# A change to a kernel

A Trainium2 kernel in raw Bass. Each change is traced through the code before it is run; then its result is given, and at the end why.

## The inputs

From the reference program:

~~~python
kernel_name = 'mk_adj_preln_d2_adj_r2_8f6950'
_drawn_inputs = setup_inputs
def setup_inputs(seed: int=0):
    np.random.seed(seed)
    _w = jnp.asarray
    def _rec_inputs():
        import jax
        import jax.numpy as jnp
        _gk = jax.random.key(seed)
        x = -0.0005207 + 1.001 * jax.random.normal(jax.random.fold_in(_gk, 1), (2048, 128), jnp.float32)
        _a = jax.random.bernoulli(jax.random.fold_in(_gk, 2), 0.0078125, (2048, 2048))
        _af = _a.astype(jnp.float32)
        adj = _af
        return (x, adj)
    x, adj = _rec_inputs()
    def _L0_gnn_setup():
        import jax, jax.numpy as jnp
        import numpy as np
        N = 8192
        U = 128
        AVG_DEGREE = 32
        key = jax.random.key(seed)
        kx, ka, kw = jax.random.split(key, 3)
        x = jax.random.normal(kx, (N, U), dtype=jnp.float32)
        adj = (jax.random.uniform(ka, (N, N)) < AVG_DEGREE / N).astype(jnp.float32)
        W = jax.random.normal(kw, (U, U), dtype=jnp.float32) * 0.05
        b = jnp.zeros((U,), dtype=jnp.float32)
        return {'x': x, 'adj': adj, 'W': W, 'b': b}
    _L0_gnn_all = _L0_gnn_setup()
    _L0_gnn_in = {k: v for k, v in _L0_gnn_all.items() if k in ('W', 'b')}
    del _L0_gnn_all
    def _L1_gnn_setup():
        import jax, jax.numpy as jnp
        import numpy as np
        N_NODE = 2048
        N_FEA_IN = 128
        N_FEA_OUT = 128
        key = jax.random.key(seed)
        k_x, k_a, k_w, k_att = jax.random.split(key, 4)
        stdv_w = 1.0 / np.sqrt(N_FEA_OUT)
        stdv_a = 1.0 / np.sqrt(2 * N_FEA_OUT)
        X = jax.random.normal(k_x, (N_NODE, N_FEA_IN), dtype=jnp.float32)
        A = jax.random.uniform(k_a, (N_NODE, N_NODE), dtype=jnp.float32)
        W = jax.random.uniform(k_w, (N_FEA_IN, N_FEA_OUT), minval=-stdv_w, maxval=stdv_w, dtype=jnp.float32)
        a = jax.random.uniform(k_att, (1, 2 * N_FEA_OUT), minval=-stdv_a, maxval=stdv_a, dtype=jnp.float32)
        return {'X': X, 'A': A, 'W': W, 'a': a}
    _L1_gnn_all = _L1_gnn_setup()
    _L1_gnn_in = {k: v for k, v in _L1_gnn_all.items() if k in ('W', 'a')}
    del _L1_gnn_all
    return {'x': x, 'adj': adj, 'L0_gnn_W': _L0_gnn_in['W'], 'L0_gnn_b': _L0_gnn_in['b'], 'L1_gnn_W': _L1_gnn_in['W'], 'L1_gnn_a': _L1_gnn_in['a']}
def setup_inputs(seed=0):
    import zlib
    import numpy as np
    out = dict(_drawn_inputs(seed))
    spreads = {'L0_gnn_b': (0.0, 0.1)}
    factors = {'L1_gnn_a': 6.568}
    for name, (base, spread) in spreads.items():
        noise = np.random.default_rng([zlib.crc32(name.encode()), seed]).standard_normal(out[name].shape)
        drawn = base * np.exp(spread * noise) if base else spread * noise
        out[name] = jnp.asarray(drawn.astype(out[name].dtype))
    for name, factor in factors.items():
        out[name] = (out[name] * factor).astype(out[name].dtype)
    return out
~~~

## The kernel

This version passes the check below. Parts that the changes do not touch are left out, as marked.

~~~python
import numpy as np
import concourse.bass as bass
import concourse.mybir as mybir
FP32 = mybir.dt.float32
FP32R = mybir.dt.float32r
INT32 = mybir.dt.int32
ALU = mybir.AluOpType
ACT = mybir.ActivationFunctionType
AX = mybir.AxisListType
EPS = 1e-5
SLOPE = 0.01
NO_RANK = 1e6
FAR = 2e4
P = 128
CH = 512
# ... lines 16 to 18 left out
        self.eng, self.sem, self.n = eng, sem, 0
    def step(self, instruction):
        self.n = self.n + 1
        instruction.then_inc(self.sem, 1)
        self.eng.wait_ge(self.sem, self.n)
class Buffers:
    pass
def buffers(nc, N, F):
    b = Buffers()
    b.N, b.F, b.T, b.C = N, F, N // P, N // CH
    T = b.T
    sb = lambda name, shape, dtype=FP32: nc.alloc_sbuf_tensor(name, shape, dtype).ap()
    b.w0_sb = sb("w0_sb", [F, F])
    b.w1_sb = sb("w1_sb", [F, F])
    b.b0_sb = sb("b0_sb", [1, F])
    b.ones_sb = sb("ones_sb", [P, P])
    b.zero_sb = sb("zero_sb", [P, P])
    b.ident = sb("ident", [P, P])
    b.a_sb = sb("a_sb", [F, 2])
    b.ab_sb = sb("ab_sb", [F, 2, P])
    b.rc_sb = sb("rc_sb", [P, T, 2])
    b.cj_sb = sb("cj_sb", [P, 1])
    b.plan_sb = sb("plan_sb", [P, 2 * P + T + 2])
    b.small = [sb(f"plan{i}", [P, T]) for i in range(3)]
    b.lim_sb = sb("lim_sb", [P, 8])
    b.count_sb = sb("count_sb", [P, 2])
    b.rank_sb = sb("rank_sb", [P, T])
    b.mixed_blocks = sb("mixed_blocks", [P, 1], INT32)[0:1, :]
    b.e_sb = sb("e_sb", [P, T, 2])
# ... lines 48 to 55 stand in the diff
    b.go_fast = sb("go_fast", [P, 1], INT32)[0:1, :]
    b.at_off = -(-nc.sbuf_base // 32) * 32
    slot_bytes = 4 * N
    nc.alloc_sbuf_tensor("arena", [P, (T + 9) * N], FP32)
    b.at = lambda name, shape, offset, dtype=FP32: nc.alloc_sbuf_tensor_at(name, shape, dtype, offset=offset).ap()
    b.slot = lambda name, shape, n, part=0, dtype=FP32: b.at(
        name, shape, b.at_off + (T + n) * slot_bytes + part * 4 * CH, dtype)
    b.x_sb = b.slot("x_sb", [P, T, F], 0)
    b.psA = nc.alloc_psum_tensor("psA", [P, N], FP32).ap()
    b.psB = nc.alloc_psum_tensor("psB", [P, N], FP32).ap()
    return b
def build_fast(nc, b, x, adjT, W0, b0, W1, a1, upper, plan, outT):
    N, F, T, C = b.N, b.F, b.T, b.C
    sem = lambda name: nc.alloc_semaphore(name)
    psA, psB, ident, stat, x_sb = b.psA, b.psB, b.ident, b.stat, b.x_sb
# ... lines 71 to 90 stand in the diff
    far_sb = plan_sb[0:3, P + T + 2:2 * P + T + 2]
    tail = b.at_off + (T + 8) * 4 * N + 512
    cls_sb = b.at("cls_sb", [P, T, 2], tail)
    u_sb = b.at("u_sb", [P, T, 3], tail + 8 * T)
    w_r = b.at("w_r", [P, T, 4], tail + 20 * T, FP32R)
    none_sb = b.at("none_sb", [P, T, 2], tail + 36 * T)
    cb_sb = b.at("cb_sb", [P, P], tail + 44 * T)
    diag_sb = b.at("diag_sb", [P, P], tail + 44 * T + 4 * P)
    sum_sb = b.at("sum_sb", [2, F], tail + 44 * T + 8 * P)
    rb01_sb = b.slot("rb01_sb", [P, N], 3)
    sel_sb = b.slot("sel_sb", [P, T, P], 1)
    ut_sb = b.slot("ut_sb", [3, N], 1)
    rb_sb = b.slot("rb_sb", [P, N], 2)
    pt_sb = b.slot("pt_sb", [4, N], 4)
    zt_sb = [b.slot(f"zt{i}_sb", [P, CH], 4, part=i) for i in range(2)]
    att_sb = [b.slot(f"att{i}_sb", [P, CH], 4, part=2 + i) for i in range(2)]
    den_hi = b.slot("den_hi", [P, T, P], 5, dtype=FP32R)
    den_lo = b.slot("den_lo", [P, T, P], 6, dtype=FP32R)
    den_sb = b.slot("den_sb", [P, T, P], 6)
    yt_sb = b.slot("yt_sb", [P, N], 2)
    y_hi = b.slot("y_hi", [P, T, F], 5, dtype=FP32R)
# ... lines 112 to 118 stand in the diff
    s_var = sem("s_variance")
# ... lines 120 to 128 stand in the diff
    s_act = sem("s_swish_done")
    s_h = sem("s_normalised")
    s_hT = sem("s_transposed")
    s_hTc = sem("s_transposed_copied")
    s_xwt = sem("s_xwt_done")
    s_xwtc = sem("s_xwt_copied")
    s_rc = sem("s_scores_done")
    s_rcc = sem("s_scores_copied")
    s_xwcc = sem("s_xw_copied")
    s_rng = sem("s_range_terms")
    s_oddall = sem("s_odd_total")
    s_ends = sem("s_row_extremes")
    s_endst = sem("s_extremes_transposed")
    s_endsd = sem("s_extremes_diagonal")
    s_endsb = sem("s_extremes_broadcast")
    s_rows = sem("s_row_totals")
    s_off = sem("s_rank_offsets")
    s_taken = sem("s_columns_taken")
# ... lines 147 to 163 left out
    s_cbp = sem("s_columns_broadcast")
    s_denfree = sem("s_den_used")
    s_z = sem("s_z_ready")
    s_den = sem("s_den_ready")
    s_denhi = sem("s_den_high_ready")
    s_denlo = sem("s_den_low_ready")
    s_zt = sem("s_zt_ready")
    s_num = sem("s_num_done")
    s_ln = sem("s_ln_ready")
    s_sub = sem("s_logit_ready")
    s_att = sem("s_att_ready")
    s_attused = sem("s_att_used")
    s_y = sem("s_y_done")
    s_yc = sem("s_y_copied")
    s_yn = sem("s_y_nodes")
    s_ync = sem("s_y_nodes_split")
    s_out = sem("s_out")
# ... lines 181 to 203 stand in the diff
                               pattern=[[-1, P]], channel_multiplier=1).then_inc(s_const, 1)
# ... lines 205 to 258 stand in the diff
            dve.tensor_reduce(lim_sb[:, 0:1], row, axis=AX.X, op=ALU.max)
            chain.step(dve.tensor_reduce(lim_sb[:, 2:3], row, axis=AX.X, op=ALU.min))
            dve.tensor_scalar(lim_sb[:, 1:2], lim_sb[:, 2:3], -1.0, None, ALU.mult).then_inc(s_ends, 1)
# ... lines 262 to 268 stand in the diff
            dve.wait_ge(s_e, 2)
# ... lines 270 to 276 stand in the diff
            dve.memset(ones, 1.0)
            chain.step(dve.tensor_scalar(below, col, lim_sb[:, 7:8], None, ALU.is_lt))
            chain.step(dve.tensor_tensor(mixed, above, below, ALU.add))
            chain.step(dve.tensor_scalar(mixed, mixed, -1.0, 1.0, ALU.mult, ALU.add))
# ... lines 281 to 287 stand in the diff
            chain.step(dve.tensor_tensor(before, before, mixed, ALU.subtract))
            chain.step(dve.tensor_scalar(before, before, b.count_sb[:, 0:1], -NO_RANK, ALU.add, ALU.add))
            chain.step(dve.tensor_tensor(before, before, mixed, ALU.mult))
# ... lines 291 to 380 stand in the diff
        def _(sp):
            with sp.If(sp.value_load(b.go_fast, min_val=0, max_val=1)):
                for c in range(C):
                    sp.wait_ge(s_t, 2 * C + c + 1)
                    sp.dma_start(chunk(outT, c), chunk(out_sb, c)).then_inc(s_out, 16)
                sp.wait_ge(s_out, 16 * C)
        @block.vector
        def _(dve):
            with dve.If(dve.value_load(b.go_fast, min_val=0, max_val=1)):
                chain = Chain(dve, s_dve2)
                mixed_blocks = dve.value_load(b.mixed_blocks, min_val=0, max_val=T)
                Q = T // 4
                def select(jb):
                    dve.tensor_tensor(sel_sb, rank_at.unsqueeze(1).to_broadcast([P, T, P]),
                                      b.rank_sb.unsqueeze(2).to_broadcast([P, T, P]), ALU.is_equal).then_inc(s_sel, 1)
                def take(jb, half):
                    dve.wait_ge(s_xwc, jb + 1)
                    dve.tensor_copy(b.xwj_sb[half], psA[:, 0:F]).then_inc(s_taken, 1)
                    dve.tensor_scalar(b.cbias[half][:, 0:1], psA[:, F:F + 1], 1.0 - SLOPE, None,
                                      ALU.mult).then_inc(s_taken, 1)
                    dve.tensor_scalar(b.cbias[half][:, 1:2], psA[:, F:F + 1], SLOPE, None, ALU.mult).then_inc(s_taken, 1)
                    dve.tensor_copy(b.cj_sb, psA[:, F:F + 1]).then_inc(s_taken, 1)
                    dve.wait_ge(s_taken, 4 * jb + 4)
                    dve.tensor_scalar(diag_sb, ident, b.cj_sb, None, ALU.mult).then_inc(s_diag, 1)
# ... lines 405 to 407 left out
                def scores(jb, qd):
                    part = slice(qd * Q, (qd + 1) * Q)
# ... lines 410 to 416 left out
                    dve.tensor_tensor(den_sb[:, part], cols, rows, ALU.add).then_inc(s_z, 1)
                    dve.wait_ge(s_z, 8 * jb + 2 * qd + 1)
                    dve.scalar_tensor_tensor(den_sb[:, part], den_sb[:, part], SLOPE, den_sb[:, part],
                                             ALU.mult, ALU.max).then_inc(s_z, 1)
                def low(jb, qd):
                    part = slice(qd * Q, (qd + 1) * Q)
                    dve.wait_ge(s_denhi, 4 * jb + qd + 1)
                    dve.tensor_tensor(den_lo[:, part], den_sb[:, part], den_hi[:, part].bitcast(FP32),
                                      ALU.subtract).then_inc(s_denlo, 1)
# ... lines 426 to 435 left out
                def block(jb, half):
                    for c in range(C):
# ... lines 438 to 443 left out
                        dve.scalar_tensor_tensor(zt_sb[c % 2], chunk(rb_sb, c), b.cbias[half][:, 0:1],
                                                 chunk(rb01_sb, c), ALU.add, ALU.max).then_inc(s_zt, 1)
# ... lines 446 to 448 left out
                        dve.tensor_tensor(att_sb[c % 2], zt_sb[c % 2], chunk(psA, c),
                                          ALU.subtract).then_inc(s_sub, 1)
                        if c == 0:
                            with dve.If(mixed_blocks > jb + 1):
                                dve.tensor_scalar(b.rank_sb, b.rank_sb, -float(P), None, ALU.add).then_inc(s_rank, 1)
# ... lines 454 to 479 left out
                for c in range(C):
                    dve.wait_ge(s_rba, c + 1)
                    dve.tensor_scalar(chunk(rb01_sb, c), chunk(rb_sb, c), SLOPE, None, ALU.mult).then_inc(s_rbd, 1)
# ... lines 483 to 487 left out
                for c in range(C):
                    dve.wait_ge(s_y, c + 1)
                    dve.tensor_copy(chunk(yt_sb, c), chunk(psB, c)).then_inc(s_yc, 1)
                for c in range(C):
                    dve.wait_ge(s_yn, c + 1)
                    part = slice(c * T // C, (c + 1) * T // C)
                    chain.step(dve.tensor_copy(flat(y_hi[:, part]), chunk(psA, c)))
                    dve.tensor_tensor(flat(y_lo[:, part]), chunk(psA, c), flat(y_hi[:, part].bitcast(FP32)),
                                      ALU.subtract).then_inc(s_ync, 1)
                for c in range(C):
                    dve.wait_ge(s_prod, 2 * C + c + 1)
                    dve.tensor_copy(chunk(out_sb, c), chunk(psB, c)).then_inc(s_t, 1)
        @block.scalar
        def _(act):
            with act.If(act.value_load(b.go_fast, min_val=0, max_val=1)):
                mixed_blocks = act.value_load(b.mixed_blocks, min_val=0, max_val=T)
                Q = T // 4
                def den_exp(jb, qd):
                    part = slice(qd * Q, (qd + 1) * Q)
                    act.wait_ge(s_z, 8 * jb + 2 * qd + 2)
                    act.activation(den_sb[:, part], den_sb[:, part], ACT.Exp).then_inc(s_den, 1)
                    act.wait_ge(s_den, 4 * jb + qd + 1)
                    act.activation(den_hi[:, part], den_sb[:, part], ACT.Copy).then_inc(s_denhi, 1)
                def block(jb, half):
                    for c in range(C):
# ... lines 513 to 518 left out
                        act.activation(chunk(psA, c), chunk(psA, c), ACT.Ln, bias=b.tiny_sb).then_inc(s_ln, 1)
                        act.wait_ge(s_sub, q + 1 + C)
                        act.activation(att_sb[c % 2], att_sb[c % 2], ACT.Exp,
                                       bias=b.cbias[half][:, 1:2]).then_inc(s_att, 1)
                for c in range(C):
                    act.wait_ge(s_p, c + 1)
                    act.activation(chunk(pt_sb, c), psB[0:4, c * CH:(c + 1) * CH], ACT.Copy).then_inc(s_pc, 1)
# ... lines 526 to 528 left out
                for c in range(C):
                    act.wait_ge(s_ut, c + 1)
                    act.activation(chunk(ut_sb, c), psB[0:3, c * CH:(c + 1) * CH], ACT.Copy).then_inc(s_utc, 1)
                with act.If(mixed_blocks > 0):
                    den_exp(0, 3)
                for c in range(C):
                    act.wait_ge(s_rb, c + 1)
                    act.activation(chunk(rb_sb, c), chunk(psB, c), ACT.Copy).then_inc(s_rba, 1)
# ... lines 537 to 541 left out
        def _(pe):
            with pe.If(pe.value_load(b.go_fast, min_val=0, max_val=1)):
# ... lines 544 to 549 left out
                def select(jb):
                    pe.wait_ge(s_sel, jb + 1)
                    for t in range(T):
                        mm = pe.matmul(psA[:, 0:F + 1], sel_sb[:, t, :], xwc_sb[:, t, :], start=(t == 0), stop=(t == T - 1))
                    mm.then_inc(s_xwc, 1)
                def broadcast(jb):
                    pe.wait_ge(s_diag, jb + 1)
                    pe.matmul(psA[:, F + P:F + 2 * P], b.ones_sb, diag_sb, start=True, stop=True).then_inc(s_cbp, 1)
# ... lines 558 to 561 left out
                def block(jb, half):
                    for c in range(C):
                        pe.wait_ge(s_sub, jb * C + c + 1)
                        for k in range(T):
# ... lines 566 to 569 left out
                            mm = pe.matmul(chunk(psA, c), den_lo[:, k, :], rhs, start=False, stop=(k == T - 1))
                            if c == C - 1 and k % 4 == 3 and k < T - 1:
                                mm.then_inc(s_denfree, 1)
                        mm.then_inc(s_num, 1)
# ... lines 574 to 587 left out
                def plain_sums(c):
                    for k in range(T):
                        mm = pe.matmul(psB[0:4, c * CH:(c + 1) * CH], w_r[:, k, :], at_r[:, k, c * CH:(c + 1) * CH],
                                       start=(k == 0), stop=(k == T - 1))
                    mm.then_inc(s_p, 1)
# ... lines 593 to 606 left out
                for t in range(T):
                    mm = pe.matmul(psA[0:2, 3 * CH:3 * CH + F], cls_sb[:, t, :], xwc_sb[:, t, 0:F],
                                   start=(t == 0), stop=(t == T - 1))
                mm.then_inc(s_cls, 1)
                by_node(3)
                pe.wait_ge(s_u, 2)
                for t in range(T):
                    tr = pe.transpose(psB[0:3, t * P:(t + 1) * P], u_sb[:, t, :], ident)
                    if t % 4 == 3:
                        tr.then_inc(s_ut, 1)
                for c in range(C):
                    pe.wait_ge(s_utc, c + 1)
                    pe.matmul(chunk(psB, c), b.ab_sb[:, 1, :], chunk(xwt_sb, c), start=True, stop=False)
                    pe.matmul(chunk(psB, c), far_sb, chunk(ut_sb, c), start=False, stop=True).then_inc(s_rb, 1)
                for c in range(C):
                    pe.wait_ge(s_rba, c + 1)
                    pe.matmul(chunk(psB, c), sum_sb, ut_sb[0:2, c * CH:(c + 1) * CH], start=True, stop=False)
                with pe.Fori(0, T // 2) as i:
                    for half in range(2):
                        with pe.If(mixed_blocks > 2 * i + half):
                            block(2 * i + half, half)
                for c in range(C):
                    pe.matmul(chunk(psB, c), b.zero_sb, chunk(rb_sb, c), start=False, stop=True).then_inc(s_y, 1)
                for c in range(C):
                    pe.wait_ge(s_yc, c + 1)
                    for t in range(4 * c, 4 * c + 4):
                        tr = pe.transpose(psA[:, t * P:(t + 1) * P], yt_sb[:, t * P:(t + 1) * P], ident)
                    tr.then_inc(s_yn, 1)
# ... lines 635 to 648 stand in the diff
    at_sb = b.at("g_at_sb", [P, T, N], b.at_off)
    x_sb = b.x_sb
    h_sb = b.slot("g_h_sb", [P, T, F], 1)
    t_sb = b.slot("g_t_sb", [P, N], 2)
    cb_sb = b.slot("g_cb_sb", [P, N], 3)
    rb_sb = b.slot("g_rb_sb", [P, N], 4)
    den_sb = [b.slot(f"g_den{i}_sb", [P, T, P], 5 + i) for i in range(2)]
    dent_sb = b.slot("g_dent_sb", [P, N], 7)
    num_sb = [b.slot(f"g_num{i}_sb", [P, CH], 8, part=i) for i in range(2)]
    rec_sb = b.slot("g_rec_sb", [P, CH], 8, part=2)
    att_sb = b.slot("g_att_sb", [P, CH], 8, part=3)
    w0_sb, w1_sb, b0_sb, ones_sb, zero_sb, a_sb, ab_sb, rc_sb, cj_sb, ident, stat, xwj_sb = (
        b.w0_sb, b.w1_sb, b.b0_sb, b.ones_sb, b.zero_sb, b.a_sb, b.ab_sb, b.rc_sb, b.cj_sb, b.ident, b.stat, b.xwj_sb)
    psA, psB = b.psA, b.psB
    s_ld = sem("s_loaded")
    s_adj = sem("s_adj_loaded")
    s_var = sem("s_variance")
    s_std = sem("s_std")
    s_h = sem("s_features_ready")
    s_prod = sem("s_product_done")
    s_t = sem("s_product_copied")
    s_wh = sem("s_dense_done")
    s_act = sem("s_swish_done")
    s_hT = sem("s_transposed")
    s_hTc = sem("s_transposed_copied")
    s_xwt = sem("s_xwt_done")
    s_xwtc = sem("s_xwt_copied")
    s_rc = sem("s_scores_done")
# ... lines 677 to 689 left out
    s_ync = sem("s_y_nodes_copied")
    s_out = sem("s_out")
    s_dve = sem("s_dve_chain")
    x_d = x.rearrange("(t p) f -> p t f", p=P)
    at_d = adjT.rearrange("(t p) n -> p t n", p=P)
    with nc.Block() as block:
        @block.sync
        def _(sp):
            with sp.If(sp.value_load(b.need_general, min_val=0, max_val=1)):
                sp.dma_start(x_sb, x_d).then_inc(s_ld, 16)
                for t in range(T):
                    sp.dma_start(at_sb[:, t, :], at_d[:, t, :]).then_inc(s_adj, 16)
                for c in range(C):
                    sp.wait_ge(s_t, 2 * C + c + 1)
                    sp.dma_start(outT[:, c * CH:(c + 1) * CH], t_sb[:, c * CH:(c + 1) * CH]).then_inc(s_out, 16)
                sp.wait_ge(s_out, 16 * C)
        @block.vector
        def _(dve):
            with dve.If(dve.value_load(b.need_general, min_val=0, max_val=1)):
                chain = Chain(dve, s_dve)
                def layernorm_relu(turn):
                    mean, var, std, rstd = (stat[:, i, :] for i in range(4))
                    chain.step(dve.tensor_reduce(mean, x_sb, axis=AX.X, op=ALU.add))
                    chain.step(dve.tensor_scalar(mean, mean, 1.0 / F, None, ALU.mult))
                    chain.step(dve.tensor_tensor(x_c, x_sb, mean.unsqueeze(2).to_broadcast([P, T, F]), ALU.subtract))
                    chain.step(dve.tensor_tensor(h_sb, x_c, x_c, ALU.mult))
                    chain.step(dve.tensor_reduce(var, h_sb, axis=AX.X, op=ALU.add))
                    dve.tensor_scalar(var, var, 1.0 / F, EPS, ALU.mult, ALU.add).then_inc(s_var, 1)
                    dve.wait_ge(s_std, turn + 1)
                    chain.step(dve.reciprocal(rstd, std))
                    dve.scalar_tensor_tensor(h_sb, x_c, 0.0, rstd.unsqueeze(2).to_broadcast([P, T, F]),
                                             ALU.max, ALU.mult).then_inc(s_h, 1)
                x_c = dent_sb.rearrange("p (t f) -> p t f", f=F)
                dve.wait_ge(s_ld, 16)
                layernorm_relu(0)
                for layer in range(2):
                    for c in range(C):
                        dve.wait_ge(s_prod, layer * C + c + 1)
                        dve.tensor_copy(t_sb[:, c * CH:(c + 1) * CH], psA[:, c * CH:(c + 1) * CH]).then_inc(s_t, 1)
                dve.wait_ge(s_act, 2)
                chain.step(dve.tensor_tensor(x_sb, x_sb, h_sb, ALU.add))
                layernorm_relu(1)
                for c in range(C):
                    dve.wait_ge(s_hT, c + 1)
                    dve.tensor_copy(t_sb[:, c * CH:(c + 1) * CH], psA[:, c * CH:(c + 1) * CH]).then_inc(s_hTc, 1)
                dve.wait_ge(s_rc, 1)
                for c in range(C):
                    dve.wait_ge(s_xwt, c + 1)
                    dve.tensor_copy(t_sb[:, c * CH:(c + 1) * CH], psB[:, c * CH:(c + 1) * CH]).then_inc(s_xwtc, 1)
                dve.wait_ge(s_rc, 1)
                dve.tensor_copy(h_sb, psA.rearrange("p (t f) -> p t f", f=F)).then_inc(s_rcc, 1)
                dve.wait_ge(s_rc, 2)
                dve.tensor_copy(rc_sb, psB[:, 0:2 * T].rearrange("p (t o) -> p t o", o=2)).then_inc(s_rcc, 1)
                dve.wait_ge(s_rc, 3)
                dve.tensor_copy(cb_sb, psA).then_inc(s_rcc, 1)
                dve.wait_ge(s_rc, 4)
# ... lines 746 to 749 left out
                with dve.Fori(0, T // 2) as i:
                    for half in range(2):
# ... lines 752 to 756 left out
                        dve.scalar_tensor_tensor(den_sb[half], den_sb[half], SLOPE, den_sb[half],
                                                 ALU.mult, ALU.max).then_inc(s_z, 1)
# ... lines 759 to 764 left out
                        for c in range(C):
# ... lines 766 to 773 left out
                            dve.scalar_tensor_tensor(att_sb, num, 0.0, rec_sb,
                                                     ALU.not_equal, ALU.mult).then_inc(s_att, 1)
                chain.n = base + T * steps
                for c in range(C):
                    dve.wait_ge(s_y, c + 1)
                    dve.tensor_copy(t_sb[:, c * CH:(c + 1) * CH], psB[:, c * CH:(c + 1) * CH]).then_inc(s_yc, 1)
                for c in range(C):
                    dve.wait_ge(s_yn, c + 1)
                    dve.tensor_copy(h_sb.rearrange("p t f -> p (t f)")[:, c * CH:(c + 1) * CH],
                                    psA[:, c * CH:(c + 1) * CH]).then_inc(s_ync, 1)
# ... lines 784 to 810 left out
        def _(pe):
            with pe.If(pe.value_load(b.need_general, min_val=0, max_val=1)):
                def propagate(ps, opened):
                    with pe.Fori(0, C) as c:
                        for k in range(T):
                            mm = pe.matmul(ps[:, bass.ds(c * CH, CH)], h_sb[:, k, :], at_sb[:, k, bass.ds(c * CH, CH)],
# ... lines 817 to 822 left out
                for layer in range(2):
# ... lines 824 to 827 left out
                    for t in range(T):
                        pe.matmul(psB[:, t * F:(t + 1) * F], t_sb[:, t * P:(t + 1) * P], w0_sb, start=True, stop=False)
                        mm = pe.matmul(psB[:, t * F:(t + 1) * F], ones_sb[0:1, :], b0_sb, start=False, stop=True)
                    mm.then_inc(s_wh, 1)
                pe.wait_ge(s_h, 2)
                for t in range(T):
                    tr = pe.transpose(psA[:, t * P:(t + 1) * P], h_sb[:, t, :], ident)
# ... lines 835 to 840 left out
                for t in range(T):
                    mm = pe.matmul(psA[:, t * F:(t + 1) * F], t_sb[:, t * P:(t + 1) * P], w1_sb, start=True, stop=True)
                mm.then_inc(s_rc, 1)
                pe.wait_ge(s_xwtc, C)
                for t in range(T):
                    mm = pe.matmul(psB[:, 2 * t:2 * t + 2], t_sb[:, t * P:(t + 1) * P], a_sb, start=True, stop=True)
                mm.then_inc(s_rc, 1)
                pe.wait_ge(s_rcc, 2)
                for side, ps in ((0, psA), (1, psB)):
                    for c in range(C):
                        mm = pe.matmul(ps[:, c * CH:(c + 1) * CH], ab_sb[:, side, :], t_sb[:, c * CH:(c + 1) * CH],
# ... lines 852 to 857 left out
                with pe.Fori(0, T // 2) as i:
                    for half in range(2):
                        jb = 2 * i + half
                        pe.wait_ge(s_den, jb + 1)
                        for c in range(C):
                            q = jb * C + c
                            pe.wait_ge(s_numc, q + 1)
                            for k in range(T):
                                mm = pe.matmul(psA[:, c * CH:(c + 1) * CH], den_sb[half][:, k, :],
# ... lines 867 to 879 left out
                for t in range(T):
                    tr = pe.transpose(psA[:, t * P:(t + 1) * P], t_sb[:, t * P:(t + 1) * P], ident)
# ... lines 882 to 892 left out
def kernel(x, adj, L0_gnn_W, L0_gnn_b, L1_gnn_W, L1_gnn_a):
    import concourse.bacc as bacc
    from concourse.bass_utils import run_bass_kernel_spmd
    x, adj, W0, b0, W1, a1 = (np.asarray(v) for v in (x, adj, L0_gnn_W, L0_gnn_b, L1_gnn_W, L1_gnn_a))
    F = x.shape[1]
# ... lines 898 to 901 left out
    T = x.shape[0] // P
# ... lines 903 to 907 left out
    ], axis=1).astype(np.float32)
# ... lines 909 to 915 left out
~~~

## The check

Each version is built for the chip and then run in the instruction-level simulator with its race detector on. The run must end, and the outputs must be finite and agree with the reference within bounds. A version can fail by a data race, a semaphore race, a deadlock, NaN or inf, wrong values, a read of memory that it has not written, or a refusal by the build. The simulator fills memory that was never written with NaN and refuses most reads of bytes that still belong to an earlier tile.

## Change 1, to the kernel above

~~~diff
--- before.py
+++ after.py
@@ -48,8 +48,10 @@
     b.cbias = [sb(f"cbias{i}_sb", [P, 2]) for i in range(2)]
     b.xwj_sb = [sb(f"xwj{i}_sb", [P, F]) for i in range(2)]
     b.stat = sb("stat", [P, 4, T])
+    b.bn_sb = sb("bn_sb", [P, T, 6])
+    b.mv_sb = sb("mv_sb", [P, T, 2])
+    b.eps_sb = sb("eps_sb", [P, 1])
     b.odd_sb = sb("odd_sb", [P, T + 1])
-    b.sq_sb = sb("sq_sb", [P, T, 2])
     b.guard = sb("guard", [P, 4])
     b.tiny_sb = sb("tiny_sb", [P, 1])
     b.need_general = sb("need_general", [P, 1], INT32)[0:1, :]
@@ -71,20 +73,19 @@
     flat = lambda ap: ap.rearrange("p t f -> p (t f)")
     chunk = lambda ap, c: ap[:, c * CH:(c + 1) * CH]
     at_r = b.at("at_r", [P, T, N], b.at_off, FP32R)
-    raw = [b.slot(f"raw{i}", [P, N], 4 + i) for i in range(3)]
-    odd = [b.slot(f"odd{i}", [P, N], 7 + i) for i in range(2)]
+    at_raw = b.at("at_raw", [P, T, N], b.at_off)
+    odd = [b.slot(f"odd{i}", [P, N], 6 + i) for i in range(2)]
     hi_r = b.slot("hi_r", [P, T, F], 1, dtype=FP32R)
     lo_r = b.slot("lo_r", [P, T, F], 2, dtype=FP32R)
     t_sb = b.slot("t_sb", [P, N], 3)
-    xc0_sb = b.slot("xc0_sb", [P, T, F], 3)
     h0_sb = b.slot("h0_sb", [P, T, F], 8)
     h_sb = b.slot("h_sb", [P, T, F], 4)
-    xc_sb = b.slot("xc_sb", [P, T, F], 5)
+    h1_sb = b.slot("h1_sb", [P, T, F], 5)
     ht_sb = b.slot("ht_sb", [P, N], 6)
     xwt_sb = b.slot("xwt_sb", [P, N], 3)
-    sq_sb = b.sq_sb
     xwc_sb = b.slot("xwc_sb", [P, T, F + 1], 7)
     upper_sb, plan_sb, lim_sb = b.xwj_sb[0], b.plan_sb, b.lim_sb
+    sq_sb = b.bn_sb[:, :, 0:2]
     rank_at = plan_sb[:, 0:P]
     block_at = plan_sb[:, P:P + T]
     pair_sb = plan_sb[0:4, P + T:P + T + 2]
@@ -112,7 +113,8 @@
     y_lo = b.slot("y_lo", [P, T, F], 6, dtype=FP32R)
     out_sb = b.slot("out_sb", [P, N], 3)
     s_ld = sem("s_loaded")
-    s_raw = [sem(f"s_raw{i}_loaded") for i in range(3)]
+    s_x = [sem(f"s_x{c}_loaded") for c in range(C)]
+    s_raw = [sem(f"s_tile{t}_loaded") for t in range(T)]
     s_const = sem("s_const")
     s_ident = sem("s_identity_cleared")
     s_ab = sem("s_a_broadcast")
@@ -120,9 +122,12 @@
     s_std = sem("s_std")
     s_split = sem("s_features_split")
     s_odd = sem("s_odd_terms")
-    s_oddsum = sem("s_odd_terms_summed")
-    s_ard = sem("s_tile_by_dve")
-    s_ara = sem("s_tile_by_act")
+    s_ara = sem("s_tile_rounded")
+    s_bn = sem("s_bn_steps")
+    s_scale = sem("s_scales_ready")
+    s_ta = sem("s_product_copied_by_act")
+    s_hTa = sem("s_transposed_copied_by_act")
+    s_xwta = sem("s_xwt_copied_by_act")
     s_prod = sem("s_product_done")
     s_t = sem("s_product_copied")
     s_wh = sem("s_dense_done")
@@ -181,23 +186,24 @@
     s_dve = sem("s_dve_chain")
     s_dve2 = sem("s_dve_chain2")
     x_d = x.rearrange("(t p) f -> p t f", p=P)
-    by_act = [t % 2 == 1 for t in range(T)]
     with nc.Block() as block:
         @block.sync
         def _(sp):
-            for dst, src in ((x_sb, x_d), (b.w0_sb, W0), (b.b0_sb, b0), (b.w1_sb, W1), (b.a_sb, a1),
-                             (upper_sb, upper), (plan_sb, plan)):
-                sp.dma_start(dst, src).then_inc(s_ld, 16)
+            for c in range(C):
+                part = slice(c * T // C, (c + 1) * T // C)
+                sp.dma_start(x_sb[:, part], x_d[:, part]).then_inc(s_x[c], 16)
             for t in range(T):
-                if t >= 3:
-                    sp.wait_ge(s_odd, t - 2)
-                    sp.wait_ge(s_ara if by_act[t - 3] else s_ard, (t - 3) // 2 + 1)
-                sp.dma_start(raw[t % 3], adjT[t * P:(t + 1) * P, :]).then_inc(s_raw[t % 3], 16)
+                sp.dma_start(at_raw[:, t, :], adjT[t * P:(t + 1) * P, :]).then_inc(s_raw[t], 16)
+                if t == 1:
+                    for dst, src in ((b.w0_sb, W0), (b.b0_sb, b0), (b.w1_sb, W1), (b.a_sb, a1),
+                                     (upper_sb, upper), (plan_sb, plan)):
+                        sp.dma_start(dst, src).then_inc(s_ld, 16)
         @block.gpsimd
         def _(pool):
             pool.memset(b.ones_sb, 1.0).then_inc(s_const, 1)
             pool.memset(b.zero_sb, 0.0).then_inc(s_const, 1)
             pool.memset(b.tiny_sb, 1e-15).then_inc(s_const, 1)
+            pool.memset(b.eps_sb, EPS).then_inc(s_const, 1)
             pool.memset(ident, 0.0).then_inc(s_ident, 1)
             pool.wait_ge(s_ident, 1)
             pool.affine_select(out=ident, in_=ident, compare_op=ALU.not_equal, fill=1.0, base=0,
@@ -205,54 +211,61 @@
         @block.vector
         def _(dve):
             chain = Chain(dve, s_dve)
-            def layernorm_relu(turn, h, x_c):
-                mean, var, std, rstd = (stat[:, i, :] for i in range(4))
-                chain.step(dve.tensor_reduce(mean, x_sb, axis=AX.X, op=ALU.add))
-                chain.step(dve.tensor_scalar(mean, mean, 1.0 / F, None, ALU.mult))
-                chain.step(dve.tensor_tensor(x_c, x_sb, mean.unsqueeze(2).to_broadcast([P, T, F]), ALU.subtract))
-                chain.step(dve.tensor_tensor(h, x_c, x_c, ALU.mult))
-                chain.step(dve.tensor_reduce(var, h, axis=AX.X, op=ALU.add))
-                dve.tensor_scalar(var, var, 1.0 / F, EPS, ALU.mult, ALU.add).then_inc(s_var, 1)
+            mean, var = b.mv_sb[:, :, 0], b.mv_sb[:, :, 1]
+            std, rstd, shift = (stat[:, i, :] for i in range(3))
+            def statistics(turn, c):
+                first = (turn * C + c) * 2 * (T // C)
+                for t in range(c * T // C, (c + 1) * T // C):
+                    dve.bn_stats(b.bn_sb[:, t, :], x_sb[:, t, :]).then_inc(s_bn, 1)
+                dve.wait_ge(s_bn, first + T // C)
+                for t in range(c * T // C, (c + 1) * T // C):
+                    dve.bn_aggr(b.mv_sb[:, t, :], b.bn_sb[:, t, :]).then_inc(s_bn, 1)
+            def scales(turn):
                 dve.wait_ge(s_std, turn + 1)
                 chain.step(dve.reciprocal(rstd, std))
-                dve.scalar_tensor_tensor(h, x_c, 0.0, rstd.unsqueeze(2).to_broadcast([P, T, F]),
-                                         ALU.max, ALU.mult).then_inc(s_h, 1)
-                dve.wait_ge(s_h, turn + 1)
+                dve.scalar_tensor_tensor(shift, mean, -1.0, rstd, ALU.mult, ALU.mult).then_inc(s_scale, 1)
             def split(src, part, hi, lo):
                 chain.step(dve.tensor_copy(hi[:, part], src[:, part]))
                 dve.tensor_tensor(lo[:, part], src[:, part], hi[:, part].bitcast(FP32),
                                   ALU.subtract).then_inc(s_split, 1)
-            dve.wait_ge(s_ld, 7 * 16)
+            for c in range(C):
+                dve.wait_ge(s_x[c], 16)
+                statistics(0, c)
+            scales(0)
+            for c in range(C):
+                dve.wait_ge(s_h, c + 1)
+                split(h0_sb, slice(c * T // C, (c + 1) * T // C), hi_r, lo_r)
+            for t in range(T):
+                dve.wait_ge(s_raw[t], 16)
+                if t >= 2:
+                    dve.wait_ge(s_odd, t - 1)
+                dve.scalar_tensor_tensor(odd[t % 2], at_raw[:, t, :], 0.5, at_raw[:, t, :], ALU.is_gt,
+                                         ALU.not_equal, accum_out=b.odd_sb[:, t:t + 1]).then_inc(s_odd, 1)
+            dve.wait_ge(s_ld, 6 * 16)
             dve.tensor_copy(b.ab_sb, b.a_sb.unsqueeze(2).to_broadcast([F, 2, P])).then_inc(s_ab, 1)
-            layernorm_relu(0, h0_sb, xc0_sb)
-            split(h0_sb, slice(0, T), hi_r, lo_r)
-            dve.wait_ge(s_split, 1)
-            for t in range(T):
-                dve.wait_ge(s_raw[t % 3], 16 * (t // 3 + 1))
-                if t >= 2:
-                    dve.wait_ge(s_oddsum, t - 1)
-                dve.scalar_tensor_tensor(odd[t % 2], raw[t % 3], 1.0, raw[t % 3],
-                                         ALU.subtract, ALU.mult).then_inc(s_odd, 1)
-                if not by_act[t]:
-                    dve.tensor_copy(at_r[:, t, :], raw[t % 3]).then_inc(s_ard, 1)
-            for layer in range(2):
-                for c in range(C):
-                    dve.wait_ge(s_prod, layer * C + c + 1)
+            for c in range(0, C, 2):
+                dve.wait_ge(s_prod, c + 1)
+                dve.tensor_copy(chunk(t_sb, c), chunk(psA, c)).then_inc(s_t, 1)
+            for c in range(C):
+                dve.wait_ge(s_act, c + 1)
+                split(h_sb, slice(c * T // C, (c + 1) * T // C), hi_r, lo_r)
+            for c in range(C + 1):
+                if c < C:
+                    dve.wait_ge(s_prod, C + c + 1)
                     dve.tensor_copy(chunk(t_sb, c), chunk(psA, c)).then_inc(s_t, 1)
-                if layer == 0:
-                    for c in range(C):
-                        dve.wait_ge(s_act, c + 1)
-                        split(h_sb, slice(c * T // C, (c + 1) * T // C), hi_r, lo_r)
-            dve.wait_ge(s_act, 2 * C)
-            chain.step(dve.tensor_tensor(x_sb, x_sb, h_sb, ALU.add))
-            layernorm_relu(1, h_sb, xc_sb)
-            for c in range(C):
+                if c > 0:
+                    part = slice((c - 1) * T // C, c * T // C)
+                    dve.wait_ge(s_act, C + c)
+                    chain.step(dve.tensor_tensor(x_sb[:, part], x_sb[:, part], h_sb[:, part], ALU.add))
+                    statistics(1, c - 1)
+            scales(1)
+            for c in range(0, C, 2):
                 dve.wait_ge(s_hT, c + 1)
                 dve.tensor_copy(chunk(ht_sb, c), chunk(psA, c)).then_inc(s_hTc, 1)
-            for c in range(C):
+            for c in range(0, C, 2):
                 dve.wait_ge(s_xwt, c + 1)
                 dve.tensor_copy(chunk(xwt_sb, c), chunk(psB, c)).then_inc(s_xwtc, 1)
-            dve.wait_ge(s_rc, 2)
+            dve.wait_ge(s_rc, 1)
             chain.step(dve.tensor_copy(b.rc_sb, psB[:, 0:2 * T].rearrange("p (t o) -> p t o", o=2)))
             dve.tensor_copy(xwc_sb[:, :, F:F + 1], b.rc_sb[:, :, 0:1]).then_inc(s_rcc, 1)
             row, col = b.rc_sb[:, :, 1], b.rc_sb[:, :, 0]
@@ -262,7 +275,7 @@
             chain.step(dve.tensor_tensor(sq_sb, b.rc_sb, b.rc_sb, ALU.mult))
             chain.step(dve.tensor_scalar(sq_sb, sq_sb, SCORE_LIMIT ** 2, None, ALU.is_le))
             dve.wait_ge(s_endst, 1)
-            chain.step(dve.tensor_reduce(lim_sb[0:2, 2:3], psA[0:2, CH:CH + P], axis=AX.X, op=ALU.max))
+            chain.step(dve.tensor_reduce(lim_sb[0:2, 2:3], psB[0:2, CH:CH + P], axis=AX.X, op=ALU.max))
             dve.tensor_scalar(lim_sb[0:2, 3:5], ident[0:2, 0:2], lim_sb[0:2, 2:3], None, ALU.mult).then_inc(s_endsd, 1)
             chain.step(dve.tensor_scalar(sq_sb, sq_sb, -1.0, 1.0, ALU.mult, ALU.add))
             dve.tensor_reduce(b.odd_sb[:, T:T + 1], sq_sb, axis=AX.XY, op=ALU.add).then_inc(s_rng, 1)
@@ -270,7 +283,7 @@
             chain.step(dve.tensor_copy(w_r[:, :, 0:2], b.e_sb))
             dve.tensor_tensor(w_r[:, :, 2:4], b.e_sb, w_r[:, :, 0:2].bitcast(FP32), ALU.subtract).then_inc(s_w, 1)
             dve.wait_ge(s_endsb, 1)
-            chain.step(dve.tensor_copy(lim_sb[:, 5:7], psA[:, CH + P:CH + P + 2]))
+            chain.step(dve.tensor_copy(lim_sb[:, 5:7], psB[:, CH + P:CH + P + 2]))
             chain.step(dve.tensor_scalar(lim_sb[:, 7:8], lim_sb[:, 5:6], -1.0, None, ALU.mult))
             above, below, mixed, before, ones = cls_sb[:, :, 0], cls_sb[:, :, 1], *b.small
             dve.tensor_scalar(above, col, lim_sb[:, 6:7], None, ALU.is_gt)
@@ -281,7 +294,7 @@
             chain.step(dve.tensor_tensor_scan(before, ones, mixed, 0.0, ALU.mult, ALU.add))
             dve.tensor_copy(b.count_sb[:, 0:1], before[:, T - 1:T]).then_inc(s_rows, 1)
             dve.wait_ge(s_off, 1)
-            chain.step(dve.tensor_copy(b.count_sb, psA[:, CH + P + 2:CH + P + 4]))
+            chain.step(dve.tensor_copy(b.count_sb, psB[:, CH + P + 2:CH + P + 4]))
             chain.step(dve.tensor_scalar(ones, block_at, b.count_sb[:, 1:2], None, ALU.is_lt))
             chain.step(dve.tensor_reduce(lim_sb[:, 2:3], ones, axis=AX.X, op=ALU.add))
             dve.tensor_copy(b.mixed_blocks, lim_sb[0:1, 2:3])
@@ -291,90 +304,129 @@
             chain.step(dve.tensor_scalar(b.rank_sb, before, NO_RANK, None, ALU.add))
             g = b.guard
             dve.wait_ge(s_oddall, 1)
-            chain.step(dve.tensor_reduce(g[:, 0:1], psA[:, 2 * CH:2 * CH + T + 1], axis=AX.X, op=ALU.add))
+            chain.step(dve.tensor_reduce(g[:, 0:1], psB[:, 2 * CH:2 * CH + T + 1], axis=AX.X, op=ALU.add))
             chain.step(dve.tensor_scalar(g[:, 1:2], g[:, 0:1], 0.0, None, ALU.is_le))
             dve.tensor_copy(b.go_fast, g[0:1, 1:2])
             dve.tensor_scalar(b.need_general, g[0:1, 1:2], -1.0, 1.0, ALU.mult, ALU.add)
         @block.scalar
         def _(act):
-            act.wait_ge(s_const, 4)
-            act.wait_ge(s_var, 1)
-            act.activation(stat[:, 2, :], stat[:, 1, :], ACT.Sqrt).then_inc(s_std, 1)
+            def normalise(turn, h):
+                act.wait_ge(s_bn, (turn + 1) * 2 * T)
+                act.activation(stat[:, 0, :], b.mv_sb[:, :, 1], ACT.Sqrt, bias=b.eps_sb).then_inc(s_std, 1)
+                act.wait_ge(s_scale, turn + 1)
+                for t in range(T):
+                    done = act.activation(h[:, t, :], x_sb[:, t, :], ACT.Relu, bias=stat[:, 2, t:t + 1],
+                                          scale=stat[:, 1, t:t + 1])
+                    if t % (T // C) == T // C - 1:
+                        done.then_inc(s_h, 1)
+            act.wait_ge(s_const, 5)
+            normalise(0, h0_sb)
             for t in range(T):
-                if by_act[t]:
-                    act.wait_ge(s_raw[t % 3], 16 * (t // 3 + 1))
-                    act.activation(at_r[:, t, :], raw[t % 3], ACT.Copy).then_inc(s_ara, 1)
                 act.wait_ge(s_odd, t + 1)
-                act.activation(odd[t % 2], odd[t % 2], ACT.Abs,
-                               accum_out=b.odd_sb[:, t:t + 1]).then_inc(s_oddsum, 1)
+                act.activation(at_r[:, t, :], at_raw[:, t, :], ACT.Copy).then_inc(s_ara, 1)
+            for c in range(1, C, 2):
+                act.wait_ge(s_prod, c + 1)
+                act.activation(chunk(t_sb, c), chunk(psA, c), ACT.Copy).then_inc(s_ta, 1)
             for layer in range(2):
                 for c in range(C):
                     act.wait_ge(s_wh, layer * C + c + 1)
+                    if layer == 1:
+                        act.wait_ge(s_split, C + c + 1)
                     act.activation(chunk(flat(h_sb), c), chunk(psB, c), ACT.Silu).then_inc(s_act, 1)
-            act.wait_ge(s_var, 2)
-            act.activation(stat[:, 2, :], stat[:, 1, :], ACT.Sqrt).then_inc(s_std, 1)
+            normalise(1, h1_sb)
+            for c in range(1, C, 2):
+                act.wait_ge(s_hT, c + 1)
+                act.activation(chunk(ht_sb, c), chunk(psA, c), ACT.Copy).then_inc(s_hTa, 1)
+            for c in range(1, C, 2):
+                act.wait_ge(s_xwt, c + 1)
+                act.activation(chunk(xwt_sb, c), chunk(psB, c), ACT.Copy).then_inc(s_xwta, 1)
             act.preload_act_table_set("natural_log_exp_and_others")
-            act.wait_ge(s_rc, 1)
-            act.activation(xwc_sb[:, :, 0:F], psA.rearrange("p (t f) -> p t f", f=F), ACT.Copy).then_inc(s_xwcc, 1)
             act.wait_ge(s_rcc, 1)
             act.activation(b.e_sb[:, :, 0:1], b.rc_sb[:, :, 1:2], ACT.Exp).then_inc(s_e, 1)
             act.activation(b.e_sb[:, :, 1:2], b.rc_sb[:, :, 1:2], ACT.Exp, scale=SLOPE).then_inc(s_e, 1)
+            for c in range(C):
+                act.wait_ge(s_rc, 2 + c)
+                act.activation(xwc_sb[:, c * T // C:(c + 1) * T // C, 0:F],
+                               chunk(psA, c).rearrange("p (t f) -> p t f", f=F), ACT.Copy).then_inc(s_xwcc, 1)
         @block.tensor
         def _(pe):
-            def dense(layer):
-                for c in range(C):
-                    pe.wait_ge(s_t, layer * C + c + 1)
-                    for t in range(c * T // C, (c + 1) * T // C):
-                        out = psB[:, t * F:(t + 1) * F]
-                        pe.matmul(out, t_sb[:, t * P:(t + 1) * P], b.w0_sb, start=True, stop=False)
-                        mm = pe.matmul(out, b.ones_sb[0:1, :], b.b0_sb, start=False, stop=True)
-                    mm.then_inc(s_wh, 1)
-            def product(ps, t, hi, lo, start, stop):
-                for c in range(C):
-                    pe.matmul(chunk(ps, c), hi[:, t, :], at_r[:, t, c * CH:(c + 1) * CH],
-                              start=start, stop=False)
-                    mm = pe.matmul(chunk(ps, c), lo[:, t, :], at_r[:, t, c * CH:(c + 1) * CH],
-                                   start=False, stop=stop)
-                    if stop:
-                        mm.then_inc(s_prod, 1)
-            pe.wait_ge(s_const, 4)
-            pe.wait_ge(s_split, 1)
-            for t in range(T):
-                pe.wait_ge(s_ara if by_act[t] else s_ard, t // 2 + 1)
-                product(psA, t, hi_r, lo_r, t == 0, t == T - 1)
-            dense(0)
+            def dense(layer, c):
+                for t in range(c * T // C, (c + 1) * T // C):
+                    out = psB[:, t * F:(t + 1) * F]
+                    pe.matmul(out, t_sb[:, t * P:(t + 1) * P], b.w0_sb, start=True, stop=False)
+                    mm = pe.matmul(out, b.ones_sb[0:1, :], b.b0_sb, start=False, stop=True)
+                mm.then_inc(s_wh, 1)
+            def product(t, c):
+                rhs = at_r[:, t, c * CH:(c + 1) * CH]
+                pe.matmul(chunk(psA, c), hi_r[:, t, :], rhs, start=(t == 0), stop=False)
+                mm = pe.matmul(chunk(psA, c), lo_r[:, t, :], rhs, start=False, stop=(t == T - 1))
+                if t == T - 1:
+                    mm.then_inc(s_prod, 1)
+            pe.wait_ge(s_const, 5)
             for t in range(T):
                 if t % (T // C) == 0:
-                    pe.wait_ge(s_split, 1 + t // (T // C) + 1)
-                product(psA, t, hi_r, lo_r, t == 0, t == T - 1)
-            dense(1)
-            pe.wait_ge(s_h, 2)
+                    pe.wait_ge(s_split, t // (T // C) + 1)
+                pe.wait_ge(s_ara, t + 1)
+                for c in range(C):
+                    product(t, c)
+            pe.wait_ge(s_ld, 6 * 16)
+            for c in range(C):
+                if c % 2 == 0:
+                    pe.wait_ge(s_t, c // 2 + 1)
+                else:
+                    pe.wait_ge(s_ta, c // 2 + 1)
+                dense(0, c)
+            for c in range(C):
+                for t in range(T):
+                    if c == 0 and t % (T // C) == 0:
+                        pe.wait_ge(s_split, C + t // (T // C) + 1)
+                    product(t, c)
+                if c > 0:
+                    pe.wait_ge(s_t, C // 2 + c)
+                    dense(1, c - 1)
+            pe.wait_ge(s_t, C // 2 + C)
+            dense(1, C - 1)
             for t in range(T):
-                tr = pe.transpose(psA[:, t * P:(t + 1) * P], h_sb[:, t, :], ident)
+                if t % (T // C) == 0:
+                    pe.wait_ge(s_h, C + t // (T // C) + 1)
+                tr = pe.transpose(psA[:, t * P:(t + 1) * P], h1_sb[:, t, :], ident)
                 if t % 4 == 3:
                     tr.then_inc(s_hT, 1)
             for c in range(C):
-                pe.wait_ge(s_hTc, c + 1)
+                if c % 2 == 0:
+                    pe.wait_ge(s_hTc, c // 2 + 1)
+                else:
+                    pe.wait_ge(s_hTa, c // 2 + 1)
                 pe.matmul(chunk(psB, c), b.w1_sb, chunk(ht_sb, c), start=True, stop=True).then_inc(s_xwt, 1)
-            for t in range(T):
-                mm = pe.matmul(psA[:, t * F:(t + 1) * F], ht_sb[:, t * P:(t + 1) * P], b.w1_sb, start=True, stop=True)
-            mm.then_inc(s_rc, 1)
-            pe.wait_ge(s_xwtc, C)
             pe.wait_ge(s_ab, 1)
             for t in range(T):
+                if t % (T // C) == 0:
+                    c = t // (T // C)
+                    if c % 2 == 0:
+                        pe.wait_ge(s_xwtc, c // 2 + 1)
+                    else:
+                        pe.wait_ge(s_xwta, c // 2 + 1)
                 mm = pe.matmul(psB[:, 2 * t:2 * t + 2], xwt_sb[:, t * P:(t + 1) * P], b.a_sb, start=True, stop=True)
             mm.then_inc(s_rc, 1)
-            pe.wait_ge(s_xwcc, 1)
+            def xw(c):
+                for t in range(c * T // C, (c + 1) * T // C):
+                    mm = pe.matmul(psA[:, t * F:(t + 1) * F], ht_sb[:, t * P:(t + 1) * P], b.w1_sb,
+                                   start=True, stop=True)
+                mm.then_inc(s_rc, 1)
+            xw(0)
             pe.wait_ge(s_ends, 1)
-            pe.transpose(psA[0:2, CH:CH + P], lim_sb[:, 0:2], ident).then_inc(s_endst, 1)
+            pe.transpose(psB[0:2, CH:CH + P], lim_sb[:, 0:2], ident).then_inc(s_endst, 1)
+            xw(1)
             pe.wait_ge(s_endsd, 1)
-            pe.matmul(psA[:, CH + P:CH + P + 2], b.ones_sb[0:2, :], lim_sb[0:2, 3:5],
+            pe.matmul(psB[:, CH + P:CH + P + 2], b.ones_sb[0:2, :], lim_sb[0:2, 3:5],
                       start=True, stop=True).then_inc(s_endsb, 1)
+            xw(2)
+            xw(3)
             pe.wait_ge(s_rng, 1)
-            pe.matmul(psA[:, 2 * CH:2 * CH + T + 1], b.ones_sb, b.odd_sb, start=True, stop=True).then_inc(s_oddall, 1)
+            pe.matmul(psB[:, 2 * CH:2 * CH + T + 1], b.ones_sb, b.odd_sb, start=True, stop=True).then_inc(s_oddall, 1)
             pe.wait_ge(s_rows, 1)
-            pe.matmul(psA[:, CH + P + 2:CH + P + 3], upper_sb, b.count_sb[:, 0:1], start=True, stop=True)
-            pe.matmul(psA[:, CH + P + 3:CH + P + 4], b.ones_sb, b.count_sb[:, 0:1],
+            pe.matmul(psB[:, CH + P + 2:CH + P + 3], upper_sb, b.count_sb[:, 0:1], start=True, stop=True)
+            pe.matmul(psB[:, CH + P + 3:CH + P + 4], b.ones_sb, b.count_sb[:, 0:1],
                       start=True, stop=True).then_inc(s_off, 1)
     with nc.Block() as block:
         @block.sync
@@ -635,14 +687,13 @@
                 for c in range(C):
                     for t in range(4 * c, 4 * c + 4):
                         pe.matmul(psB[:, t * P:(t + 1) * P], x_sb[:, t, :], ident, start=(t % 4 == 0), stop=False)
-                pe.wait_ge(s_ync, C)
-                for t in range(T):
-                    for c in range(C):
+                    for t in range(T):
+                        if c == 0 and t % 4 == 0:
+                            pe.wait_ge(s_ync, t // 4 + 1)
                         rhs = at_r[:, t, c * CH:(c + 1) * CH]
                         pe.matmul(chunk(psB, c), y_hi[:, t, :], rhs, start=False, stop=False)
                         mm = pe.matmul(chunk(psB, c), y_lo[:, t, :], rhs, start=False, stop=(t == T - 1))
-                        if t == T - 1:
-                            mm.then_inc(s_prod, 1)
+                    mm.then_inc(s_prod, 1)
 def build_general(nc, b, x, adjT, outT):
     N, F, T, C = b.N, b.F, b.T, b.C
     sem = lambda name: nc.alloc_semaphore("g_" + name)
~~~

### Trace

1. Hunks in order.
   - Buffers: adds `bn_sb`, `mv_sb`, `eps_sb`; `sq_sb` becomes a view of `bn_sb`.
   - Slots: `at_raw` lies on the bytes of `at_r`; `odd` moves to slots 6 and 7; `h1_sb` is slot 5; `xc` buffers go.
   - Semaphores: `s_x[4]`, `s_raw[16]`, `s_bn`, `s_scale`, `s_ta`, `s_hTa`, `s_xwta` arrive; `s_ard`, `s_oddsum` go.
   - Sync: four x loads, sixteen adjacency loads without waits, six small loads on `s_ld`.
   - Pool: a fourth memset makes `s_const` 5.
   - Vector and scalar: bn statistics, Relu normalisation on ACT, odd test with `accum_out`, in-place rounding, copies shared by chunk parity.
   - Tensor: layer 2 product is chunk-outer, `xw(c)` is interleaved, small results move from psA to psB banks 1 and 2.
   - Second block: the last product is chunk-outer.

2. Does the space hold? T=16, C=4, F=128. The arena is 25 * 8192 = 204800 bytes. Small tensors: six of 512 = 3072, a 8, ab 1024, rc 128, cj 4, plan 1096, small 192, lim 32, count 8, rank 64, mixed 4, e 128, cbias 16, xwj 1024, stat 256, odd 68, guard 16, three of 4 = 12, bn 384, mv 128, eps 4. The sum is 7668. Rounding each to 32 bytes adds 316, giving 7984. The total is 212784 against about 208 KiB (224 KiB less 16 KiB, the Trainium skill's SBUF size section). It fits narrowly, on the assumption of 32-byte padding; any builder constants would have to fit in what is left.

3. Semaphore number: the added arrays bring 20 where 3 stood. The printed lists of both builds, with the left-out lines, stay well below 256.

4. Constants: `ones`, `zero`, `tiny`, `eps`, then `affine_select` give 5. ACT and PE wait for 5, so all five are finished. The `s_ld` group is w0, b0, w1, a, upper, plan: 6 * 16 = 96, and both waits ask for 96, the full sum. Each x part and each adjacency tile has its own semaphore.

5. Statistics counts. Turn 0, c=0: `first`=0, four `bn_stats` bring 4, wait 4, four `bn_aggr` bring 8. c=1: first 8, wait 12. c=3: first 24, wait 28, end 32. ACT waits `(turn + 1) * 2 * T` = 32. Turn 1: c=0 has first 32, wait 36; the end is 64, which ACT awaits. Every wait equals all increments issued so far by the one engine.

6. Normalisation. ACT writes std in `stat[:, 0]` with bias `eps_sb`; DVE waits `s_std`, steps the reciprocal through `chain`, writes shift = -mean*rstd and increments `s_scale`. ACT then computes Relu(rstd*x + shift), the LayerNorm and ReLU wanted. Both `[P, 1]` operands are legal for ACTIVATE. Is `mean` visible to DVE? Its `s_std` wait follows ACT's wait on `s_bn` 32. Does only the fourth Relu's `s_h` cover the earlier three? ScalarE is strict FIFO in the Trainium skill's engine-queue account, so that increment follows them. Turn 1 rewrites `stat` only after DVE has waited for all four `s_h`, so no reader remains.

7. Can rounding in place destroy what the odd test reads? DVE reads `at_raw[:, t, :]` and increments `s_odd`; ACT has `act.wait_ge(s_odd, t + 1)` before it writes `at_r[:, t, :]`. t=0 waits 1, t=7 waits 8, t=15 waits 16. The DMA is ordered before it through DVE's wait on `s_raw[t]`. DVE reuses `odd[t % 2]` after `s_odd` t-1, so t=2 waits 1 and t=15 waits 14, which includes tile t-2. PE reads after `s_ara` t+1. On entries 0 and 1, `(a > 0.5) != a` is 0, so the column total is 0, as the fast path needs. The ordering closes; the legality of `accum_out` on this instruction is something the Trainium skill does not say, beyond an accumulator output being a second instruction.

8. First split and product. `h0_sb` parts wait `s_h` 1 to 4; `s_split` reaches 4. PE waits `t // 4 + 1`: t=0 for 1, t=12 for 4. At t=15 `s_prod` becomes 1 to 4, a bank each. DVE takes banks 0, 2 (`s_t` 1, 2), ACT banks 1, 3 (`s_ta` 1, 2). `dense(0, c)` waits 1, 1, 2, 2 on the right ones. Readers and PE sit in different banks.

9. Layer 2. Could `hi_r` be overwritten under the first product? Split c waits `s_act` c+1, which follows `s_wh` and so all first products. `s_split` goes 5 to 8; PE at c=0 waits 5, 6, 7, 8. DVE's loop copies chunk c after `s_prod` 5+c, bringing `s_t` to 3, 4, 5, 6; PE's `C // 2 + c` asks 3, 4, 5 and the tail asks 6. At c=1 DVE needs `s_act` 5, hence `dense(1, 0)`, which needs `s_t` 3, already issued. No cycle. Silu of layer 1 overwrites `h_sb` after `s_split` 5+c, so the split has read it. The residual add waits `s_act` 4+c and is chained before `bn_stats`; `x_sb`'s ACT readers of turn 0 ended before `s_h` 4.

10. Transposes. PE waits `s_h` 5 to 8 and writes psA, whose last DVE reader is covered by `s_t` 6. `ht_sb` lies on `odd[0]`; ACT has waited `s_odd` 16, and DVE's own write comes long after its waits on later stages. Chunk waits `s_hTc`/`s_hTa` are 1, 1, 2, 2. psB's Silu reads precede the `s_h` increments on ACT. `xwt_sb` overlays `t_sb`, last read in `dense(1, 3)`, which precedes `s_xwt`.

11. Scores. Bank 0 of psB is rewritten after `s_xwtc` 1, bank 1's copy is ACT's. `s_rc` is 1 for scores, then 2 to 5 for `xw(0..3)`. DVE waits 1, ACT waits `2 + c`. Does ACT stall PE? ACT needs only `s_rcc` 1 first, given by DVE after `s_rc` 1. `xwc_sb` holds 16*129*4 = 8256 bytes, 64 into slot 8 where `h0_sb` was; its readers ended with the first splits, and `tail` starts at 512.

12. The move to psB. The transpose writes bank 1 after `s_xwta` 1 was met in the score loop. DVE's reduce of it is chained before `s_endsd`, which PE awaits before the next write in bank 1. `s_endsb` lets DVE read `CH + P`; that copy is chained before `s_rows`, which PE awaits before the two offset matmuls. The odd total goes to bank 2, last read as xwt chunk 2, covered by `s_xwtc` 2. ACT's copies read psA banks that PE has left. All DVE reads name psB too. `odd_sb` columns reach PE through `s_odd`, ACT and `s_ara` 16, the last one through `s_rng`.

13. `sq_sb` now overlays `bn_sb`: the last `bn_aggr` is covered by `s_std` 2, which follows `s_bn` 64. The removed `s_xwcc` wait protected psA bank writes that no longer exist in psA. Consumers of `xwc_sb` are in the second block; printed `go_fast` values already rely on that block boundary.

14. Last product. Bank c gets four identity matmuls, start only at t%4==0, then sixteen hi/lo pairs. At c=0 PE waits `s_ync` 1 to 4, which covers tiles 0-3 to 12-15. `s_prod` becomes 9 to 12, as DVE's `2 * C + c + 1` expects. DVE reads bank c while PE fills bank c+1, and `out_sb` is slot 3, apart from slots 0, 5, 6 still read.

15. No fault was found. The riskiest new access is the in-place write of `at_r` over `at_raw`, closed by `act.wait_ge(s_odd, t + 1)`. What remains open is the narrow space margin and builder acceptance of `accum_out`. The forecast is a pass.

Verdict before the run: it passes the check (chance of passing: 81 in 100).

### Result

The version deadlocked.

~~~text
DeadlockException: Deadlock detected!
simulate(): machine quiescent with 5 timeline(s) still parked — deadlock:
  The program has branches, so an instruction said to be still to come may never run.
  Core 0: SP is stuck at I-968 (DMACopy, kernel.py:437): s_product_copied (Sem135) is 10 and must be >= 11. Everything found on this core that adds to it has run; DVE I-1402 (TensorCopy, kernel.py:551) is the last in program order.
  Core 0: PL is stuck at I-2465 (EventSemaphore): barrier_Pool_Activation_PE_DVE_SP_gather (Sem96) is 3 and must be >= 4. SP I-2462 (Drain, just before kernel.py:749) would add 1, but comes 3 instructions after I-968, where SP is stuck; 4 more instructions would add to it.
  Core 0: DVE is stuck at I-2461 (EventSemaphore, just before kernel.py:759): barrier_Pool_Activation_PE_DVE_SP_release (Sem97) is 0 and must be >= 1. PL I-2466 (EventSemaphore) would add 4, but comes 1 instruction after I-2465, where PL is stuck; 1 more instruction would add to it.
  Core 0: ACT is stuck at I-2457 (EventSemaphore, just before kernel.py:840): barrier_Pool_Activation_PE_DVE_SP_release (Sem97) is 0 and must be >= 1. PL I-2466 (EventSemaphore) would add 4, but comes 1 instruction after I-2465, where PL is stuck; 1 more instruction would add to it.
  Core 0: PE is stuck at I-2459 (EventSemaphore, just before kernel.py:863): barrier_Pool_Activation_PE_DVE_SP_release (Sem97) is 0 and must be >= 1. PL I-2466 (EventSemaphore) would add 4, but comes 1 instruction after I-2465, where PL is stuck; 1 more instruction would add to it.
~~~

## Trying a fix

The message parks SP at its copy of the output, with `s_product_copied` (`s_t`) at 10 where 11 is required, and nothing left to add to it. In the first block DVE now increments `s_t` only for chunks 0 and 2 of the first product, because `for c in range(0, C, 2):` gives the odd chunks to ACT and `s_ta`. That makes 2, the second product makes 6, and the four copies to `out_sb` make 10. SP still asks `2 * C + c + 1`, which is 9, 10, 11, 12, so c = 2 never passes. The other four engines wait at the end barrier behind SP. The wait must start from `C // 2 + C`, as PE's `s_t` waits already do. Correcting SP's base keeps the shared copies. DVE's `2 * C + c + 1` counts `s_prod`, still 8 before this product, and stays.

~~~diff
--- before.py
+++ after.py
@@ -434,5 +434,5 @@
             with sp.If(sp.value_load(b.go_fast, min_val=0, max_val=1)):
                 for c in range(C):
-                    sp.wait_ge(s_t, 2 * C + c + 1)
+                    sp.wait_ge(s_t, C // 2 + C + c + 1)
                     sp.dma_start(chunk(outT, c), chunk(out_sb, c)).then_inc(s_out, 16)
                 sp.wait_ge(s_out, 16 * C)
~~~

SP now asks for 7, 8, 9 and 10, and DVE's copy of output chunk c brings `s_t` to exactly 7 + c, so each DMA follows the copy it reads and all four are issued. The total of 6 before the second block rests on printed lines. No space or semaphore is added. The remaining risk is a value error, since the outputs were never compared, or a left-out wait that counts differently; the run's reach to the last chunks makes both unlikely. Chance of passing: 92 in 100.

The patched version passed the check.

The run confirms that the output stores complete and the values hold on the fast path; the patched version was not run on a chip. The patch cures the fault, each store waits for its own copy, and nothing of the change is given up. "as PE's `s_t` waits already do" is inexact: PE starts from `C // 2` (`pe.wait_ge(s_t, C // 2 + c)`), and only its last wait asks `C // 2 + C`.

## Why change 1 failed

The rule comes from the code: a wait on a counting semaphore is met only if the increments issued reach its threshold. Before the change DVE copied every chunk of both products itself, so `s_t` entered the second block at `2 * C`, the base that SP's wait assumes. The moved base also made the stores that did run wait two copies too long. A chip would hang as well: by the code no further increment exists.

The trace in hindsight. Step 14 went wrong. It checked `s_prod` against DVE's `2 * C + c + 1` and moved on to `out_sb`'s slots, without visiting the other wait of the same shape, SP's `sp.wait_ge(s_t, 2 * C + c + 1)` before the output DMA. `s_prod` still gets 8 in the first block; `s_t` does not.

The number was already in the trace: step 9 recorded `s_t` ending at 6, and step 10 used it again. Adding the four increments of the printed second block was all that remained.

Step 2 also miscounted, without bearing on the failure. Its unpadded sum of 7668 is right, but rounding each tensor to 32 bytes adds 332, not 316, which gives 8000, a total of 212800 and a narrower margin. The padding itself is an assumption; the build's success shows only that the space sufficed.

The builder's acceptance of `accum_out`, left open in steps 7 and 15, is settled by the runs. Step 15's "No fault was found" fell with step 14.

To carry over. When a change moves some of a semaphore's increments to another semaphore, recount every wait on the old one to the end of the kernel, unchanged lines in later blocks included, against its new running total.
